# A change to a kernel

A Trainium2 kernel in raw Bass. Each change is traced through the code before it is run; then its result is given, and at the end why.

## The inputs

The reference program's inputs, by name, type and shape:

~~~text
x: float32 [3125, 128]
src: int32 [100000]
dst: int32 [100000]
edge_attr_3: float32 [100000, 3]
edge_weight: float32 [100000]
L0_gnn_W: float32 [128, 128]
L0_gnn_a_s: float32 [128]
L0_gnn_a_d: float32 [128]
L1_gnn_W_up0: float32 [32, 32]
L1_gnn_W_up1: float32 [32, 32]
L1_gnn_mlp_w0: float32 [8, 64]
L1_gnn_mlp_b0: float32 [64]
L1_gnn_mlp_w1: float32 [64, 64]
L1_gnn_mlp_b1: float32 [64]
L1_gnn_mlp_w2: float32 [64, 128]
L1_gnn_mlp_b2: float32 [128]
L1_gnn_W_out0: float32 [64, 32]
L1_gnn_W_out1: float32 [64, 32]
L2_gnn_W_l: float32 [128, 128]
L2_gnn_b_l: float32 [128]
L2_gnn_W_r: float32 [128, 128]
L2_gnn_ln_gamma: float32 [128]
L2_gnn_ln_beta: float32 [128]
L3_gnn_W1: float32 [128, 128]
L3_gnn_b1: float32 [128]
L3_gnn_W2: float32 [128, 128]
L3_gnn_b2: float32 [128]
L3_gnn_W3: float32 [128, 128]
L3_gnn_b3: float32 [128]
~~~

## The kernel

This version passes the check below. Parts that the changes do not touch are left out, as marked.

~~~python
from contextlib import ExitStack
import concourse.bass as bass
from concourse import mybir
F32 = mybir.dt.float32
F16 = mybir.dt.float16
BF16 = mybir.dt.bfloat16
I32 = mybir.dt.int32
ALU = mybir.AluOpType
ACT = mybir.ActivationFunctionType
AX = mybir.AxisListType.X
RMAX = bass.bass_isa.ReduceOp.max
P = 128
D = 128
N = 3125
NT = -(-N // P)
NP = NT * P
E = 100000
BLK = 512
CPB = BLK // P
NB = -(-E // BLK)
NC = NB * CPB
EP = NB * BLK
RP = NB // 2
NR = NT + 1
CEN = (NP + P) // 2
GT = 5
NG = NT // GT
GW = GT * P
HW = GW // 2
BANK = 512
MUL = 32
NBAS = 8
HID = 64
SEG = EP // (P // NBAS)
ZW = D + 2
SLOPE = 0.2
# ... lines 37 to 45 stand in the diff
    eng.wait_ge(sem, value)
    eng.sem_inc(carrier, 1)
class Memory:
    def __init__(self, nc, ctx, phase):
        self.nc, self.ctx, self.phase, self.numbers = nc, ctx, phase, []
    def sb(self, name, shape, dt=F32):
        return self.ctx.enter_context(self.nc.sbuf_tensor(f"{self.phase}_{name}", shape, dt))
    def ps(self, name, shape, dt=F32):
        return self.ctx.enter_context(self.nc.psum_tensor(f"{self.phase}_{name}", shape, dt))
    def sem(self, name):
        one = self.ctx.enter_context(self.nc.semaphore(f"{self.phase}_{name}"))
        self.numbers.append(one.num)
        return one
    def clear_at_exit(self):
        runs = []
        for num in sorted(self.numbers):
            if runs and runs[-1].stop == num:
                runs[-1] = range(runs[-1].start, num + 1)
            else:
                runs.append(range(num, num + 1))
        for run in runs:
            self.ctx.callback(self.nc.all_engine_barrier, sems_to_clear=run)
    def sems(self, names):
        return [self.sem(n) for n in names.split()]
class Steps:
    def __init__(self, eng, sem, carrier, base=0, per_turn=None):
        self.eng, self.sem, self.carrier, self.base, self.per_turn, self.n = eng, sem, carrier, base, per_turn, 0
    def done(self, ins):
        self.n += 1
        ins.then_inc(self.sem, 1)
    def wait(self):
        self.eng.wait_ge(self.sem, self.base + self.n)
    def wait_gated(self):
# ... lines 79 to 108 stand in the diff
        rad = sb("rad", [P, SEG])
        rad_in = sb("rad_in", [P, SEG])
        basis = sb("basis", [P, SEG])
        part = sb("part", [P, 1], I32)
        part4 = sb("part4", [P, 1], I32)
        centre = sb("centre", [P, 1])
        vec = sb("vec", [P, NC, 3])
        sq = sb("sq", [P, NC, 3])
        nrm = sb("nrm", [P, NC])
        inv = sb("inv", [P, NC])
# ... lines 119 to 134 stand in the diff
        block = ctx.enter_context(nc.Block())
        @block.sync
        def _(sp):
            sp.dma_start(w_oi[:, :], a["w0"]).then_inc(in_w, 16)
            sp.dma_start(wz[:, 0:D], a["w0T"]).then_inc(in_w, 16)
            sp.dma_start(a2[:, 0:1], a["a_s"]).then_inc(in_w, 16)
            sp.dma_start(a2[:, 1:2], a["a_d"]).then_inc(in_w, 16)
            sp.dma_start(dblk[:, :], a["dst_blk"]).then_inc(in_dst, 16)
            sp.dma_start(xT[:, :], a["xT"]).then_inc(in_x, 16)
            for k in range(NBAS):
                q = P // NBAS
                sp.dma_start(rad_in[k * q:(k + 1) * q, :], a["radius"]).then_inc(in_len, 16)
# ... lines 147 to 154 stand in the diff
            sp.dma_start(d["unit"], unit[:, :, :]).then_inc(stored, 16)
# ... lines 156 to 174 stand in the diff
            dve.wait_ge(in_dst, 16)
            dve.wait_ge(iotas, 1)
            c.done(nc.vector.tensor_copy(part_f[:, :], part[:, :]))
# ... lines 178 to 209 stand in the diff
                                            ps_z[i % 2][:, 0:(s1 - s0) * ZW])
# ... lines 211 to 244 stand in the diff
            c.done(nc.vector.tensor_tensor(sq[:, :, :], vec[:, :, :], vec[:, :, :], ALU.mult))
            c.wait()
            nc.vector.tensor_reduce(nrm[:, :], sq[:, :, :], AX, ALU.add).then_inc(sumsq, 1)
# ... lines 248 to 252 left out
            nc.vector.tensor_tensor(unit[:, :, :], vec[:, :, :],
                                    inv[:, :].rearrange("p (c o) -> p c o", o=1).to_broadcast([P, NC, 3]),
                                    ALU.mult).then_inc(unit_ready, 1)
            dve.wait_ge(exped, 1)
            nc.vector.scalar_tensor_tensor(basis[:, :], rad_in[:, :], 1.0, basis[:, :], ALU.is_le,
# ... lines 258 to 267 stand in the diff
            act.wait_ge(centre_ready, 1)
            nc.scalar.activation(rad[:, :], rad[:, :], ACT.Square, bias=centre[:, 0:1],
                                 scale=float(NBAS - 1)).then_inc(squared, 1)
            act.wait_ge(squared, 1)
            nc.scalar.activation(basis[:, :], rad[:, :], ACT.Exp, scale=-0.5).then_inc(exped, 1)
        @block.tensor
        def _(pe):
            pe.wait_ge(in_w, 64)
            nc.tensor.matmul(ps_v[:, 0:2], w_oi[:, :], a2[:, :], start=True, stop=True).then_inc(v_ready, 1)
            pe.wait_ge(wz_ready, 1)
            pe.wait_ge(in_x, 16)
            for i, (s0, s1) in enumerate(groups):
                if i >= 2:
                    pe.wait_ge(z_copied, i - 1)
                for s in range(s0, s1):
# ... lines 283 to 426 stand in the diff
        self.mv = mem.sb(f"{tag}_mv", [P, GT, 2])
        self.var = mem.sb(f"{tag}_var", [P, GT])
        self.std = mem.sb(f"{tag}_std", [P, GT])
        self.rstd = mem.sb(f"{tag}_rstd", [P, GT])
        self.var_ready, self.std_ready = mem.sem(f"{tag}_var_ready"), mem.sem(f"{tag}_std_ready")
        self.eps = eps
NORM_STEPS = 4
def norm_on_vector(nc, dve, c, nb, turn, src, dst):
    for r in range(GT):
        last = nc.vector.bn_stats(nb.stats[:, r, :], src[:, r, :])
# ... lines 437 to 439 left out
        last = nc.vector.bn_aggr(nb.mv[:, r, :], nb.stats[:, r, :])
# ... lines 441 to 447 left out
        last = nc.vector.tensor_scalar(dst[:, r, :], src[:, r, :], nb.mv[:, r, 0:1], nb.rstd[:, r:r + 1],
                                       ALU.subtract, ALU.mult)
# ... lines 450 to 453 left out
def attention(nc, a, d, keep, AT):
    with ExitStack() as ctx:
        mem = Memory(nc, ctx, "att")
        sb, ps, sem = mem.sb, mem.ps, mem.sem
# ... lines 458 to 466 left out
        up = sb("up", [P, D])
        den, rec = sb("den", [P, GT]), sb("rec", [P, GT])
        nb = NormBuffers(mem, "ln", LN_EPS)
        acc = ps("acc", [P, GT * BANK])
        px = ps("px", [P, 3 * BANK])
        acc_v = acc[:, :].rearrange("p (r c) -> p r c", c=BANK)
        carrier, chain, chain0 = mem.sems("carrier chain chain0")
        in_z, in_up, rows_c, rows_tp, rows_copied, rows_stored, in_rows, in_x = mem.sems(
            "in_z in_up rows_c rows_tp rows_copied rows_stored in_rows in_x")
        e_ready, q_done, p_ready, p_used, z_ready, up_ready, up_zero = mem.sems(
            "e_ready q_done p_ready p_used z_ready up_ready up_zero")
        acc_done, acc_free, x1_ready, x1t_ready, x1t_copied, tab_ready, tab_copied, stored = mem.sems(
            "acc_done acc_free x1_ready x1t_ready x1t_copied tab_ready tab_copied stored")
        table = d["table"].rearrange("(t p) f -> p t f", p=P)
# ... lines 481 to 483 left out
        block = ctx.enter_context(nc.Block())
# ... lines 485 to 488 left out
        def _(sp):
# ... lines 490 to 505 left out
        def _(pool):
            with pool.Fori(0, NG) as g:
                nc.gpsimd.dma_start(xg[:, :, :], x_v[:, bass.ds(g * GT, GT), :]).then_inc(in_x, 16)
                gate(pool, x1_ready, g + 1, carrier)
                nc.gpsimd.dma_start(x1_v[:, bass.ds(g * GT, GT), :], x1g[:, :, :]).then_inc(stored, 16)
                gate(pool, tab_copied, g + 1, carrier)
                nc.gpsimd.dma_start(table[:, bass.ds(g * GT, GT), :], xg[:, :, :]).then_inc(stored, 16)
                gate(pool, stored, 32 * (g + 1), carrier)
        @block.scalar
        def _(act):
            act.wait_ge(z_ready, 1)
            with act.Fori(0, NG) as g:
                gate(act, in_rows, 16 * (g + 1), carrier)
                with act.Fori(0, GT) as i:
                    for k in range(GT):
# ... lines 521 to 525 left out
                        nc.scalar.activation(e2[k % E2R][:, :], rows[:, 1, :], ACT.Exp,
                                             bias=es_low[:, bass.ds(s, 1)]).then_inc(e_ready, 1)
                norm_on_scalar(nc, act, nb, g)
        @block.vector
        def _(dve):
            c = Steps(dve, chain0, carrier)
            nc.vector.memset(up[:, :], 0.0).then_inc(up_zero, 1)
            dve.wait_ge(in_z, 16)
# ... lines 534 to 540 stand in the diff
            c.wait()
            c.done(nc.vector.tensor_scalar(ul[:, :], u[:, :], SLOPE, None, ALU.mult))
# ... lines 543 to 556 left out
            per_turn = 3 + NORM_STEPS
# ... lines 558 to 596 left out
                last = nc.tensor.transpose(px[0:NT, i * P:(i + 1) * P], row_c[:, i, :], keep["ident"][:, :])
# ... lines 598 to 617 left out
                    last = nc.tensor.transpose(px[:, r * P:(r + 1) * P], x1g[:, r, :], keep["ident"][:, :])
# ... lines 619 to 624 left out
def edge_messages(nc, a, d, keep):
    with ExitStack() as ctx:
        mem = Memory(nc, ctx, "edge")
        sb, ps, sem = mem.sb, mem.ps, mem.sem
        rng = keep["rng"]
        U = 2
        CPU = CPB // U
        iota = sb("iota", [P, NP], F16)
        src_i, dst_i, dst_c = sb("src_i", [P, NC], I32), sb("dst_i", [P, NC], I32), sb("dst_c", [P, NC])
# ... lines 634 to 636 left out
        w2 = sb("w2", [HID + 1, D])
# ... lines 638 to 648 left out
        carrier, chain, idx_copied, iotas, in_edges, in_w, in_unit, centred, scaled = mem.sems(
            "carrier chain idx_copied iotas in_edges in_w in_unit centred scaled")
        basis_in, h1p_ready, h1_ready, h2p_ready, h2_ready, w_ready = mem.sems(
            "basis_in h1p_ready h1_ready h2p_ready h2_ready w_ready")
        g_used, mid_ready, mid_used, acc_free, msg_copied, stored = mem.sems(
            "g_used mid_ready mid_used acc_free msg_copied stored")
        gathered = [[sem(f"gathered{u}{k}") for k in range(CPU)] for u in range(U)]
        mem.clear_at_exit()
        block = ctx.enter_context(nc.Block())
# ... lines 658 to 817 left out
SPLIT_STEPS = 4
def split_on_vector(nc, c, src, rest, tabs, g):
    hi, mid, lo = (t[:, bass.ds(g * GT, GT), :] for t in tabs)
# ... lines 821 to 839 left out
        mem = Memory(nc, ctx, "upd")
        sb, ps = mem.sb, mem.ps
        raw, wo = sb("raw", [P, 2, MUL]), sb("wo", [P, 2, D])
# ... lines 843 to 848 left out
        pt = ps("pt", [P, BANK])
        carrier, chain, chain0, in_w, in_msg, in_x, out_ready, x2_ready, stored, wo_ready = mem.sems(
            "carrier chain chain0 in_w in_msg in_x out_ready x2_ready stored wo_ready")
# ... lines 852 to 855 left out
        block = ctx.enter_context(nc.Block())
# ... lines 857 to 874 left out
        def _(act):
            act.wait_ge(deg_cut, 1)
            nc.scalar.activation(root[:, :], root[:, :], ACT.Sqrt).then_inc(rooted, 1)
            with act.Fori(0, NG) as g:
                norm_on_scalar(nc, act, nb, g)
# ... lines 880 to 882 left out
            c.done(nc.vector.tensor_scalar(root[:, :], keep["deg"][:, :], 1.0, None, ALU.max))
            c.wait()
            nc.vector.tensor_scalar(has[:, :], keep["deg"][:, :], 0.0, None, ALU.is_gt)
# ... lines 886 to 933 left out
        mem = Memory(nc, ctx, "sage")
        sb, ps = mem.sb, mem.ps
# ... lines 936 to 941 left out
        carrier, chain, in_w, in_x, agg_ready, agg_copied, xt_ready, xt_copied = mem.sems(
            "carrier chain in_w in_x agg_ready agg_copied xt_ready xt_copied")
        f_ready, p_free, f_sum, gelu_done, x3_ready, stored = mem.sems(
            "f_ready p_free f_sum gelu_done x3_ready stored")
        x2_v, x3_v = tiles_view(d["x2"]), tiles_view(d["x3"])
        mem.clear_at_exit()
        block = ctx.enter_context(nc.Block())
        @block.sync
        def _(sp):
            for dst, src in ((wl, "wlT"), (wr, "wrT")):
                sp.dma_start(dst[:, :], a[src]).then_inc(in_w, 16)
            for dst, src in ((bias, "bl"), (gamma, "gamma"), (beta, "beta")):
                sp.dma_start(dst[:, :], a[src].to_broadcast([P, D])).then_inc(in_w, 16)
            with sp.Fori(0, NG) as g:
                sp.dma_start(x2g[:, :, :], x2_v[:, bass.ds(g * GT, GT), :]).then_inc(in_x, 16)
                sp.wait_ge(x3_ready, g + 1)
                sp.dma_start(x3_v[:, bass.ds(g * GT, GT), :], y[:, :, :]).then_inc(stored, 16)
                gate(sp, stored, 16 * (g + 1), carrier)
        @block.scalar
        def _(act):
            with act.Fori(0, NG) as g:
                act.wait_ge(xt_ready, g + 1)
                nc.scalar.copy(flat(x2T[:, :, :]), px[:, 0:GW]).then_inc(xt_copied, 1)
                act.wait_ge(agg_ready, g + 1)
                nc.scalar.copy(flat(aggT[:, :, :]).rearrange("p (h c) -> p h c", h=2), halves(agg)
                               ).then_inc(agg_copied, 1)
                act.wait_ge(f_sum, g + 1)
                nc.scalar.activation(f[:, :, :], f[:, :, :], ACT.Gelu).then_inc(gelu_done, 1)
                norm_on_scalar(nc, act, nb1, g)
                norm_on_scalar(nc, act, nb2, g)
# ... lines 972 to 976 left out
            def over_tiles(v):
                return v[:, :].rearrange("p (o f) -> p o f", o=1).to_broadcast([P, GT, D])
# ... lines 979 to 1012 left out
                    last = nc.tensor.transpose(px[:, r * P:(r + 1) * P], x2g[:, r, :], keep["ident"][:, :])
# ... lines 1014 to 1025 left out
        mem = Memory(nc, ctx, "proj")
        sb, ps = mem.sb, mem.ps
        w = sb("w", [P, D])
        xg, xT, hg, rest = (sb(n, [P, GT, D]) for n in ("xg", "xT", "hg", "rest"))
        px, ph = ps("px", [P, 2 * BANK]), ps("ph", [P, 2 * BANK])
        carrier, chain, in_w, in_x, xt_ready, xt_copied, h_ready, h_split = mem.sems(
            "carrier chain in_w in_x xt_ready xt_copied h_ready h_split")
        x3_v = tiles_view(d["x3"])
        mem.clear_at_exit()
        block = ctx.enter_context(nc.Block())
        @block.sync
        def _(sp):
            sp.dma_start(w[:, :], a["g1"]).then_inc(in_w, 16)
            with sp.Fori(0, NG) as g:
                sp.dma_start(xg[:, :, :], x3_v[:, bass.ds(g * GT, GT), :]).then_inc(in_x, 16)
                gate(sp, xt_ready, g + 1, carrier)
        @block.scalar
        def _(act):
            with act.Fori(0, NG) as g:
                act.wait_ge(xt_ready, g + 1)
                nc.scalar.copy(flat(xT[:, :, :]), px[:, 0:GW]).then_inc(xt_copied, 1)
# ... lines 1047 to 1065 left out
                    last = nc.tensor.transpose(px[:, r * P:(r + 1) * P], xg[:, r, :], keep["ident"][:, :])
# ... lines 1067 to 1075 left out
        last = nc.vector.tensor_scalar(dst[:, r, :], src[:, r * P:(r + 1) * P],
                                       factor[:, bass.ds(g * GT + r, 1)], None, ALU.mult)
    c.done(last)
def gcn(nc, a, d, keep, layer, tabs, next_tabs, AT, out):
    final = next_tabs is None
    with ExitStack() as ctx:
        mem = Memory(nc, ctx, f"gcn{layer}")
        sb, ps = mem.sb, mem.ps
# ... lines 1084 to 1088 left out
        carrier, chain, in_w, in_row, in_x, agg_ready, agg_scaled, ht_ready, h_ready, done, out_ready, stored = mem.sems(
            "carrier chain in_w in_row in_x agg_ready agg_scaled ht_ready h_ready done out_ready stored")
        x3_v, out_v = tiles_view(d["x3"]), tiles_view(out)
        mem.clear_at_exit()
        block = ctx.enter_context(nc.Block())
# ... lines 1094 to 1108 left out
        def _(act):
            act.wait_ge(in_w, 16 if final else 32)
            with act.Fori(0, NG) as g:
                act.wait_ge(agg_scaled, g + 1)
                nc.scalar.activation(flat(hT[:, :, :]), flat(hT[:, :, :]), ACT.Identity if final else ACT.Relu,
                                     bias=b[:, 0:1]).then_inc(ht_ready, 1)
                if final:
                    norm_on_scalar(nc, act, nb, g)
        @block.vector
        def _(dve):
            per_turn = 1 + NORM_STEPS if final else 1 + SPLIT_STEPS
# ... lines 1120 to 1143 left out
        def _(pe):
            pe.wait_ge(in_w, 16 if final else 32)
            with pe.Fori(0, NG) as g:
# ... lines 1147 to 1149 left out
                for r in range(GT):
                    if final:
                        last = nc.tensor.transpose(ph[:, r * P:(r + 1) * P], hT[:, r, :], keep["ident"][:, :])
                    else:
                        last = nc.tensor.matmul(ph[:, r * P:(r + 1) * P], hT[:, r, :], w[:, :], start=True,
                                                stop=True, skip_group_check=True)
                last.then_inc(h_ready, 1)
def build(nc, a, out):
    def dram(name, shape, dt=F32):
# ... lines 1159 to 1165 stand in the diff
        "x3": dram("x3_d", (NP, D)), "dis": dram("dis_d", (1, NP)),
    }
    with ExitStack() as ctx:
        def sb(name, shape, dt=F32):
            return ctx.enter_context(nc.sbuf_tensor(name, shape, dt))
# ... lines 1171 to 1177 stand in the diff
        build_counts(nc, a, d, keep, AT)
        attention(nc, a, d, keep, AT)
# ... lines 1180 to 1189 left out
def kernel(**inputs):
# ... lines 1191 to 1202 left out
    dst = padded(v["dst"], EP, NP - 1)
    col = lambda w: w.reshape(-1, 1)
# ... lines 1205 to 1227 left out
~~~

## The check

Each version is built for the chip and then run in the instruction-level simulator with its race detector on. The run must end, and the outputs must be finite and agree with the reference within bounds. A version can fail by a data race, a semaphore race, a deadlock, NaN or inf, wrong values, a read of memory that it has not written, or a refusal by the build. The simulator fills memory that was never written with NaN and refuses most reads of bytes that still belong to an earlier tile.

## Change 1, to the kernel above

~~~diff
--- before.py
+++ after.py
@@ -37,9 +37,13 @@
 LN_EPS = 1e-5
 TINY = 1e-30
 A_BANKS = -(-NP // BANK)
-SLICE = NP // CPB
 LEAST = 3
-TGROUPS = [(0, 7), (7, 13), (13, 19), (19, 25)]
+CPG = 2
+NGRAN = NC // CPG
+GPB = CPB // CPG
+WIN = 16
+NW = NP // WIN
+RW = NT * WIN
 def bank_cols(b):
     return b * BANK, min(NP, (b + 1) * BANK)
 def gate(eng, sem, value, carrier):
@@ -79,30 +83,86 @@
         gate(self.eng, self.sem, self.base + self.n, self.carrier)
     def close(self):
         assert self.n == self.per_turn, self.n
-def load_range(eng, rng, t):
-    lo = eng.value_load(rng[0:1, bass.ds(t, 1)], min_val=0, max_val=NB - LEAST)
-    n = eng.value_load(rng[0:1, bass.ds(t + NR, 1)], min_val=LEAST, max_val=NB)
-    cum = eng.value_load(rng[0:1, bass.ds(t + 2 * NR, 1)], min_val=0, max_val=NB * NR)
+def load_range(eng, rng, t, count=NR, last=NB, least=LEAST):
+    lo = eng.value_load(rng[0:1, bass.ds(t, 1)], min_val=0, max_val=last - least)
+    n = eng.value_load(rng[0:1, bass.ds(t + count, 1)], min_val=least, max_val=last)
+    cum = eng.value_load(rng[0:1, bass.ds(t + 2 * count, 1)], min_val=0, max_val=last * count)
     return lo, n, cum
+class RangeBuffers:
+    def __init__(self, mem, tag, count, pieces, width, total, least):
+        self.count, self.pieces, self.width, self.total, self.least = count, pieces, width, total, least
+        self.low, self.high = mem.sb(f"{tag}_low", [RP, pieces]), mem.sb(f"{tag}_high", [RP, pieces])
+        self.begin, self.end = mem.sb(f"{tag}_begin", [RP, count]), mem.sb(f"{tag}_end", [RP, count])
+        self.up, self.down = mem.sb(f"{tag}_up", [RP, pieces]), mem.sb(f"{tag}_down", [RP, pieces])
+        self.act1, self.act2 = (mem.sb(f"{tag}_act{i}", [RP, count, pieces]) for i in (1, 2))
+        self.scan = [mem.sb(f"{tag}_scan{i}", [1, count]) for i in range(2)]
+        self.out = mem.sb(f"{tag}_out", [1, 3 * count])
+    def number(self, nc):
+        for t, step, n, base, mult in ((self.begin, self.width, self.count, 0, 0),
+                                       (self.end, self.width, self.count, self.width, 0),
+                                       (self.up, 1, self.pieces, 1, self.pieces),
+                                       (self.down, -1, self.pieces, self.total, -self.pieces)):
+            nc.gpsimd.iota(t[:, :], pattern=[[step, n]], base=base, channel_multiplier=mult,
+                           allow_small_or_imprecise_dtypes=True)
+    def extremes(self, nc, c, dst, ext):
+        pieces = dst[:, :].rearrange("p (b e) -> p b e", b=self.pieces)
+        nc.vector.tensor_reduce(self.low[:, :], pieces, AX, ALU.min)
+        c.done(nc.vector.tensor_reduce(self.high[:, :], pieces, AX, ALU.max))
+        c.wait()
+        shape = [RP, self.count, self.pieces]
+        def each_run(v):
+            return v[:, :].rearrange("p (o b) -> p o b", o=1).to_broadcast(shape)
+        def each_piece(v):
+            return v[:, :].rearrange("p (t o) -> p t o", o=1).to_broadcast(shape)
+        a1, a2 = self.act1[:, :, :], self.act2[:, :, :]
+        nc.vector.tensor_tensor(a1, each_run(self.low), each_piece(self.end), ALU.is_lt)
+        c.done(nc.vector.tensor_tensor(a2, each_run(self.high), each_piece(self.begin), ALU.is_ge))
+        c.wait()
+        c.done(nc.vector.tensor_tensor(a1, a1, a2, ALU.mult))
+        for i, number in enumerate((self.down, self.up)):
+            c.wait()
+            c.done(nc.vector.tensor_tensor(a2, a1, each_run(number), ALU.mult))
+            c.wait()
+            c.done(nc.vector.tensor_reduce(ext[:, i * self.count:(i + 1) * self.count], a2, AX, ALU.max))
+        c.wait()
+    def table(self, nc, c, ext, table):
+        count, total = self.count, float(self.total)
+        lo, n, cum = (self.out[:, i * count:(i + 1) * count] for i in range(3))
+        c.done(nc.vector.tensor_scalar(lo, ext[:, 0:count], -1.0, total, ALU.mult, ALU.add))
+        c.wait()
+        c.done(nc.vector.tensor_scalar(lo, lo, total - self.least, None, ALU.min))
+        c.wait()
+        c.done(nc.vector.tensor_tensor(n, ext[:, count:2 * count], lo, ALU.subtract))
+        c.wait()
+        c.done(nc.vector.tensor_scalar(n, n, float(self.least), None, ALU.max))
+        c.wait()
+        nc.vector.memset(self.scan[0][:, 0:1], 0.0)
+        c.done(nc.vector.tensor_copy(self.scan[0][:, 1:count], n[:, 0:count - 1]))
+        c.wait()
+        step, k = 1, 0
+        while step < count:
+            src, dst = self.scan[k % 2], self.scan[(k + 1) % 2]
+            nc.vector.tensor_copy(dst[:, 0:step], src[:, 0:step])
+            c.done(nc.vector.tensor_tensor(dst[:, step:count], src[:, step:count], src[:, 0:count - step], ALU.add))
+            c.wait()
+            step, k = 2 * step, k + 1
+        c.done(nc.vector.tensor_copy(cum, self.scan[k % 2][:, :]))
+        c.wait()
+        c.done(nc.vector.tensor_copy(table[:, :], self.out[:, :]))
 def prepare(nc, a, d, keep):
     with ExitStack() as ctx:
         mem = Memory(nc, ctx, "prep")
         sb, ps, sem = mem.sb, mem.ps, mem.sem
         dblk = sb("dblk", [RP, 2 * BLK], I32)
-        bmin, bmax = sb("bmin", [RP, 2]), sb("bmax", [RP, 2])
-        t_lo, t_hi = sb("t_lo", [RP, NR]), sb("t_hi", [RP, NR])
-        b_up, b_down = sb("b_up", [RP, 2]), sb("b_down", [RP, 2])
-        act1, act2 = sb("act1", [RP, NR, 2]), sb("act2", [RP, NR, 2])
-        ext = sb("ext", [RP, 2 * NR])
-        ext_all = sb("ext_all", [RP, 2 * NR])
-        scan = [sb(f"scan{i}", [1, NR]) for i in range(2)]
-        rng_f = sb("rng_f", [1, 3 * NR])
+        tiles = RangeBuffers(mem, "tiles", NR, 2, P, NB, LEAST)
+        wins = RangeBuffers(mem, "wins", NW, 2 * GPB, WIN, NGRAN, 1)
+        ext, ext_all = sb("ext", [RP, 2 * (NR + NW)]), sb("ext_all", [RP, 2 * (NR + NW)])
+        wins_i = sb("wins_i", [1, 3 * NW], I32)
+        es2, es2_all, es_inv = sb("es2", [P, 2]), sb("es2_all", [P, 2]), sb("es_inv", [P, 1])
         w_oi = sb("w_oi", [P, D])
         wz = sb("wz", [P, ZW])
         a2 = sb("a2", [P, 2])
-        vs_rep = sb("vs_rep", [P, P])
         xT = sb("xT", [P, NP])
-        es_row, es_shift = sb("es_row", [P, NP]), sb("es_shift", [P, NP])
         part_f = sb("part_f", [P, 1])
         cols = sb("cols", [P, P])
         z = sb("z", [P, NT, ZW])
@@ -119,16 +179,15 @@
         unit = sb("unit", [P, NC, 3])
         ps_v = ps("ps_v", [P, BANK])
         ps_z = [ps(f"ps_z{i}", [P, BANK]) for i in range(2)]
-        ps_e = [ps(f"ps_e{i}", [P, BANK]) for i in range(2)]
         carrier = sem("carrier")
         in_dst, in_w, in_x, in_len, in_vec = (sem(n) for n in ("in_dst", "in_w", "in_x", "in_len", "in_vec"))
         iotas, chain, extremes, reduced = (sem(n) for n in ("iotas", "chain", "extremes", "reduced"))
-        v_ready, wz_ready, z_ready, z_copied, es_ready, es_copied = (
-            sem(n) for n in ("v_ready", "wz_ready", "z_ready", "z_copied", "es_ready", "es_copied"))
+        v_ready, wz_ready, z_ready, z_copied, es_ready, es_reduced = (
+            sem(n) for n in ("v_ready", "wz_ready", "z_ready", "z_copied", "es_ready", "es_reduced"))
+        wins_ready = sem("wins_ready")
         centre_ready, clipped, squared, exped, sumsq, rooted, basis_ready, unit_ready, z_all, stored = (
             sem(n) for n in ("centre_ready", "clipped", "squared", "exped", "sumsq", "rooted", "basis_ready",
                              "unit_ready", "z_all", "stored"))
-        shifted = sem("shifted")
         ZB = 3
         groups = [(s, min(NT, s + ZB)) for s in range(0, NT, ZB)]
         mem.clear_at_exit()
@@ -147,8 +206,8 @@
             sp.dma_start(vec[:, :, :], a["vec"]).then_inc(in_vec, 16)
             sp.wait_ge(z_all, 1)
             sp.dma_start(d["z"], z[:, :, :]).then_inc(stored, 16)
-            sp.wait_ge(shifted, 1)
-            sp.dma_start(d["es_row"], es_shift[0:1, :]).then_inc(stored, 16)
+            sp.wait_ge(wins_ready, 1)
+            sp.dma_start(d["wins"], wins_i[:, :]).then_inc(stored, 16)
             sp.wait_ge(basis_ready, 1)
             sp.dma_start(d["basis_pk"], basis[:, :]).then_inc(stored, 16)
             sp.wait_ge(unit_ready, 1)
@@ -156,19 +215,15 @@
             sp.wait_ge(stored, 64)
         @block.gpsimd
         def _(pool):
-            nc.gpsimd.iota(t_lo[:, :], pattern=[[P, NR]], base=0, channel_multiplier=0,
-                           allow_small_or_imprecise_dtypes=True)
-            nc.gpsimd.iota(t_hi[:, :], pattern=[[P, NR]], base=P, channel_multiplier=0,
-                           allow_small_or_imprecise_dtypes=True)
-            nc.gpsimd.iota(b_up[:, :], pattern=[[1, 2]], base=1, channel_multiplier=2,
-                           allow_small_or_imprecise_dtypes=True)
-            nc.gpsimd.iota(b_down[:, :], pattern=[[-1, 2]], base=NB, channel_multiplier=-2,
-                           allow_small_or_imprecise_dtypes=True)
+            for r in (tiles, wins):
+                r.number(nc)
             nc.gpsimd.iota(cols[:, :], pattern=[[1, P]], base=0, channel_multiplier=0,
                            allow_small_or_imprecise_dtypes=True)
             nc.gpsimd.iota(part[:, :], pattern=[[0, 1]], base=0, channel_multiplier=1).then_inc(iotas, 1)
             pool.wait_ge(extremes, 1)
             nc.gpsimd.partition_all_reduce(ext_all[:, :], ext[:, :], RP, RMAX).then_inc(reduced, 1)
+            pool.wait_ge(es_ready, 1)
+            nc.gpsimd.partition_all_reduce(es2_all[:, :], es2[:, :], P, RMAX).then_inc(es_reduced, 1)
         @block.vector
         def _(dve):
             c = Steps(dve, chain, carrier)
@@ -178,32 +233,12 @@
             c.done(nc.vector.tensor_scalar(part4[:, :], part[:, :], 4, None, ALU.arith_shift_right))
             c.wait()
             nc.vector.tensor_scalar(centre[:, :], part4[:, :], -1.0, None, ALU.mult).then_inc(centre_ready, 1)
-            for ident in (keep["ident"], keep["ident_bf"]):
-                c.done(nc.vector.tensor_scalar(ident[:, :], cols[:, :], part_f[:, 0:1], None, ALU.is_equal))
+            c.done(nc.vector.tensor_scalar(keep["ident"][:, :], cols[:, :], part_f[:, 0:1], None, ALU.is_equal))
             dve.wait_ge(v_ready, 1)
-            c.done(nc.vector.tensor_copy(wz[:, D:ZW], ps_v[:, 0:2]))
-            c.wait()
-            nc.vector.tensor_copy(vs_rep[:, :], wz[:, D:D + 1].to_broadcast([P, P])).then_inc(wz_ready, 1)
-            dv = dblk[:, :].rearrange("p (b e) -> p b e", b=2)
-            nc.vector.tensor_reduce(bmin[:, :], dv, AX, ALU.min)
-            c.done(nc.vector.tensor_reduce(bmax[:, :], dv, AX, ALU.max))
-            c.wait()
-            def over_tiles(v):
-                return v[:, :].rearrange("p (o b) -> p o b", o=1).to_broadcast([RP, NR, 2])
-            def over_blocks(v):
-                return v[:, :].rearrange("p (t o) -> p t o", o=1).to_broadcast([RP, NR, 2])
-            nc.vector.tensor_tensor(act1[:, :, :], over_tiles(bmin), over_blocks(t_hi), ALU.is_lt)
-            c.done(nc.vector.tensor_tensor(act2[:, :, :], over_tiles(bmax), over_blocks(t_lo), ALU.is_ge))
-            c.wait()
-            c.done(nc.vector.tensor_tensor(act1[:, :, :], act1[:, :, :], act2[:, :, :], ALU.mult))
-            c.wait()
-            c.done(nc.vector.tensor_tensor(act2[:, :, :], act1[:, :, :], over_tiles(b_down), ALU.mult))
-            c.wait()
-            c.done(nc.vector.tensor_reduce(ext[:, 0:NR], act2[:, :, :], AX, ALU.max))
-            c.wait()
-            c.done(nc.vector.tensor_tensor(act2[:, :, :], act1[:, :, :], over_tiles(b_up), ALU.mult))
-            c.wait()
-            nc.vector.tensor_reduce(ext[:, NR:2 * NR], act2[:, :, :], AX, ALU.max).then_inc(extremes, 1)
+            nc.vector.tensor_copy(wz[:, D:ZW], ps_v[:, 0:2]).then_inc(wz_ready, 1)
+            tiles.extremes(nc, c, dblk, ext[:, 0:2 * NR])
+            wins.extremes(nc, c, dblk, ext[:, 2 * NR:2 * (NR + NW)])
+            dve.sem_inc(extremes, 1)
             for i, (s0, s1) in enumerate(groups):
                 dve.wait_ge(z_ready, i + 1)
                 ins = nc.vector.tensor_copy(z[:, s0:s1, :].rearrange("p t w -> p (t w)"),
@@ -211,34 +246,26 @@
                 ins.then_inc(z_copied, 1)
             dve.wait_ge(z_copied, len(groups))
             dve.sem_inc(z_all, 1)
+            nc.vector.tensor_reduce(es2[:, 0:1], z[:, :, D], AX, ALU.max)
+            c.done(nc.vector.tensor_reduce(es2[:, 1:2], z[:, :, D], AX, ALU.min))
+            c.wait()
+            nc.vector.tensor_scalar(es2[:, 1:2], es2[:, 1:2], -1.0, None, ALU.mult).then_inc(es_ready, 1)
             dve.wait_ge(reduced, 1)
-            lo, n, cum = (rng_f[:, i * NR:(i + 1) * NR] for i in range(3))
-            c.done(nc.vector.tensor_scalar(lo, ext_all[0:1, 0:NR], -1.0, float(NB), ALU.mult, ALU.add))
-            c.wait()
-            c.done(nc.vector.tensor_scalar(lo, lo, float(NB - LEAST), None, ALU.min))
-            c.wait()
-            c.done(nc.vector.tensor_tensor(n, ext_all[0:1, NR:2 * NR], lo, ALU.subtract))
-            c.wait()
-            c.done(nc.vector.tensor_scalar(n, n, float(LEAST), None, ALU.max))
-            c.wait()
-            nc.vector.memset(scan[0][:, 0:1], 0.0)
-            c.done(nc.vector.tensor_copy(scan[0][:, 1:NR], n[:, 0:NR - 1]))
-            c.wait()
-            step, k = 1, 0
-            while step < NR:
-                src, dst = scan[k % 2], scan[(k + 1) % 2]
-                nc.vector.tensor_copy(dst[:, 0:step], src[:, 0:step])
-                c.done(nc.vector.tensor_tensor(dst[:, step:NR], src[:, step:NR], src[:, 0:NR - step], ALU.add))
-                c.wait()
-                step, k = 2 * step, k + 1
-            c.done(nc.vector.tensor_copy(cum, scan[k % 2][:, :]))
-            c.wait()
-            c.done(nc.vector.tensor_copy(keep["rng"][:, :], rng_f[:, :]))
-            dve.wait_ge(es_copied, A_BANKS)
-            c.done(nc.vector.tensor_reduce(keep["es_min"][:, :], es_row[:, :], AX, ALU.min))
-            c.wait()
-            nc.vector.tensor_scalar(es_shift[:, :], es_row[:, :], keep["es_min"][:, 0:1], None,
-                                    ALU.subtract).then_inc(shifted, 1)
+            tiles.table(nc, c, ext_all[0:1, 0:2 * NR], keep["rng"])
+            wins.table(nc, c, ext_all[0:1, 2 * NR:2 * (NR + NW)], wins_i)
+            c.wait()
+            dve.sem_inc(wins_ready, 1)
+            dve.wait_ge(es_reduced, 1)
+            c.done(nc.vector.tensor_scalar(keep["es_min"][:, :], es2_all[:, 1:2], -1.0, None, ALU.mult))
+            c.done(nc.vector.tensor_scalar(keep["es_range"][:, :], es2_all[:, 0:1], es2_all[:, 1:2], TINY, ALU.add,
+                                           ALU.max))
+            c.wait()
+            c.done(nc.vector.reciprocal(es_inv[:, :], keep["es_range"][:, :]))
+            c.wait()
+            c.done(nc.vector.tensor_scalar(keep["score"][:, :], z[:, :, D], keep["es_min"][:, 0:1],
+                                           es_inv[:, 0:1], ALU.subtract, ALU.mult))
+            c.wait()
+            c.done(nc.vector.tensor_scalar(keep["score"][:, :], keep["score"][:, :], 1.0, None, ALU.min))
             dve.wait_ge(in_len, 16 * NBAS)
             nc.vector.tensor_scalar(rad[:, :], rad_in[:, :], 0.0, 1.0, ALU.max, ALU.min).then_inc(clipped, 1)
             dve.wait_ge(in_vec, 16)
@@ -258,10 +285,6 @@
                                            ALU.mult).then_inc(basis_ready, 1)
         @block.scalar
         def _(act):
-            for b in range(A_BANKS):
-                c0, c1 = bank_cols(b)
-                act.wait_ge(es_ready, b + 1)
-                nc.scalar.copy(es_row[:, c0:c1], ps_e[b % 2][:, 0:c1 - c0]).then_inc(es_copied, 1)
             act.wait_ge(sumsq, 1)
             nc.scalar.activation(nrm[:, :], nrm[:, :], ACT.Sqrt).then_inc(rooted, 1)
             act.wait_ge(clipped, 1)
@@ -283,144 +306,149 @@
                     last = nc.tensor.matmul(ps_z[i % 2][:, (s - s0) * ZW:(s - s0 + 1) * ZW],
                                             xT[:, s * P:(s + 1) * P], wz[:, :], start=True, stop=True)
                 last.then_inc(z_ready, 1)
+def build_counts(nc, a, d, keep, AT):
+    with ExitStack() as ctx:
+        mem = Memory(nc, ctx, "count")
+        sb, ps = mem.sb, mem.ps
+        rng = sb("rng", [1, 3 * NW], I32)
+        ints = sb("ints", [P, NP], I32)
+        src_i, dst_i, t1, t2 = (ints[:, i * NC:(i + 1) * NC] for i in range(4))
+        l_key, r_key = sb("l_key", [P, NC]), sb("r_key", [P, NC])
+        iota_l, iota_r = sb("iota_l", [P, P], F16), sb("iota_r", [P, RW], F16)
+        win_key = sb("win_key", [P, NW])
+        zero_l, zero_r, ones = sb("zero_l", [P, P], BF16), sb("zero_r", [P, RW], BF16), sb("ones", [P, P], BF16)
+        L = [sb(f"L{k}", [P, P], BF16) for k in range(CPG)]
+        R = [sb(f"R{k}", [P, RW], BF16) for k in range(CPG)]
+        best = sb("best", [P, NP])
+        deg_t = sb("deg_t", [NT, P])
+        deg_row = ints[0:1, :].bitcast(F32)
+        acc = [ps(f"acc{i}", [P, BANK]) for i in range(2)]
+        pd = ps("pd", [P, 2 * BANK])
+        pt = ps("pt", [P, 2 * BANK])
+        carrier, iotas, constants, in_edges, in_rng, chain, oh_ready, oh_free, win_done, win_copied, all_copied = mem.sems(
+            "carrier iotas constants in_edges in_rng chain oh_ready oh_free win_done win_copied all_copied")
+        deg_ready, deg_copied, deg_stored, deg_in, deg_tp, folded, best_tp, best_used = mem.sems(
+            "deg_ready deg_copied deg_stored deg_in deg_tp folded best_tp best_used")
+        mem.clear_at_exit()
+        block = ctx.enter_context(nc.Block())
+        @block.sync
+        def _(sp):
+            sp.dma_start(src_i, a["src"]).then_inc(in_edges, 16)
+            sp.dma_start(dst_i, a["dst"]).then_inc(in_edges, 16)
+            sp.dma_start(rng[:, :], d["wins"]).then_inc(in_rng, 16)
+            sp.wait_ge(deg_copied, A_BANKS)
+            sp.dma_start(d["deg"], deg_row[:, :]).then_inc(deg_stored, 16)
+            sp.wait_ge(deg_stored, 16)
+            sp.dma_start(deg_t[:, :], d["deg"].rearrange("o (t p) -> (o t) p", p=P)).then_inc(deg_in, 16)
+        @block.gpsimd
+        def _(pool):
+            nc.gpsimd.iota(iota_l[:, :], pattern=[[1, P]], base=0, channel_multiplier=0,
+                           allow_small_or_imprecise_dtypes=True)
+            nc.gpsimd.iota(iota_r[:, :], pattern=[[1, RW]], base=0, channel_multiplier=0,
+                           allow_small_or_imprecise_dtypes=True)
+            nc.gpsimd.iota(win_key[:, :], pattern=[[P, NW]], base=0, channel_multiplier=0,
+                           allow_small_or_imprecise_dtypes=True).then_inc(iotas, 1)
+        @block.vector
+        def _(dve):
+            c = Steps(dve, chain, carrier)
+            nc.vector.memset(zero_l[:, :], 0.0)
+            nc.vector.memset(zero_r[:, :], 0.0)
+            nc.vector.memset(ones[:, :], 1.0).then_inc(constants, 1)
+            dve.wait_ge(in_edges, 32)
+            c.done(nc.vector.tensor_scalar(t1, src_i, 7, 4, ALU.arith_shift_right,
+                                           ALU.logical_shift_left))
+            c.done(nc.vector.tensor_scalar(t2, dst_i, WIN - 1, None, ALU.bitwise_and))
+            c.wait()
+            c.done(nc.vector.tensor_tensor(r_key[:, :], t1, t2, ALU.add))
+            c.wait()
+            c.done(nc.vector.tensor_scalar(t1, dst_i, 4, 7, ALU.arith_shift_right,
+                                           ALU.logical_shift_left))
+            c.done(nc.vector.tensor_scalar(t2, src_i, P - 1, None, ALU.bitwise_and))
+            c.wait()
+            c.done(nc.vector.tensor_tensor(l_key[:, :], t1, t2, ALU.add))
+            c.wait()
+            dve.wait_ge(iotas, 1)
+            dve.sem_inc(oh_free, CPG)
+            gate(dve, in_rng, 16, carrier)
+            with dve.Fori(0, NW) as w:
+                lo, n, cum = load_range(dve, rng, w, NW, NGRAN, 1)
+                with dve.Fori(0, n) as j:
+                    for k in range(CPG):
+                        col = nc.s_assert_within((lo + j) * CPG + k, 0, NC - 1)
+                        dve.wait_ge(oh_free, (cum + j) * CPG + k + 1)
+                        nc.vector.tensor_scalar(L[k][:, :], iota_l[:, :], win_key[:, bass.ds(w, 1)],
+                                                l_key[:, bass.ds(col, 1)], ALU.add, ALU.is_equal)
+                        nc.vector.tensor_scalar(R[k][:, :], iota_r[:, :], r_key[:, bass.ds(col, 1)], None,
+                                                ALU.is_equal).then_inc(oh_ready, 1)
+            dve.wait_ge(all_copied, 1)
+            c.done(nc.vector.tensor_scalar(best[:, :], AT[:, 0, :], keep["score"][:, 0:1], None, ALU.min))
+            for s in range(1, NT):
+                c.wait()
+                c.done(nc.vector.scalar_tensor_tensor(best[:, :], AT[:, s, :], keep["score"][:, s:s + 1],
+                                                      best[:, :], ALU.min, ALU.max))
+            c.wait()
+            dve.sem_inc(folded, 1)
+            for g in range(NG):
+                dve.wait_ge(best_tp, g + 1)
+                nc.vector.tensor_reduce(keep["es_max"][:, g * GT:(g + 1) * GT],
+                                        pt[:, 0:GW].rearrange("p (t s) -> p t s", s=P), AX,
+                                        ALU.max).then_inc(best_used, 1)
+            dve.wait_ge(deg_tp, 1)
+            nc.vector.tensor_copy(keep["deg"][:, :], pd[:, 0:NT])
+        @block.scalar
+        def _(act):
+            act.sem_inc(win_copied, 2)
+            with act.Fori(0, NW // 2) as w2:
+                for i in range(2):
+                    w = w2 * 2 + i
+                    act.wait_ge(win_done, w + 1)
+                    nc.scalar.copy(AT[:, :, bass.ds(w * WIN, WIN)],
+                                   acc[i][:, 0:RW].rearrange("p (s w) -> p s w", w=WIN)).then_inc(win_copied, 1)
+            act.wait_ge(win_copied, NW + 2)
+            act.sem_inc(all_copied, 2)
+            for b in range(A_BANKS):
+                c0, c1 = bank_cols(b)
+                act.wait_ge(deg_ready, b + 1)
+                nc.scalar.copy(deg_row[:, c0:c1], pd[0:1, (b % 2) * BANK:(b % 2) * BANK + c1 - c0]
+                               ).then_inc(deg_copied, 1)
+        @block.tensor
+        def _(pe):
+            def mark(i, start):
+                return nc.tensor.matmul(acc[i][:, 0:RW], zero_l[:, :], zero_r[:, :], start=start, stop=True,
+                                        skip_group_check=True)
+            gate(pe, in_rng, 16, carrier)
+            gate(pe, constants, 1, carrier)
+            with pe.Fori(0, NW // 2) as w2:
+                for i in range(2):
+                    w = w2 * 2 + i
+                    lo, n, cum = load_range(pe, rng, w, NW, NGRAN, 1)
+                    gate(pe, win_copied, w + 1, carrier)
+                    mark(i, True)
+                    with pe.Fori(0, n) as j:
+                        for k in range(CPG):
+                            pe.wait_ge(oh_ready, (cum + j) * CPG + k + 1)
+                            nc.tensor.matmul(acc[i][:, 0:RW], L[k][:, :], R[k][:, :], start=False, stop=True,
+                                             skip_group_check=True).then_inc(oh_free, 1)
+                    mark(i, False).then_inc(win_done, 1)
+            pe.wait_ge(all_copied, 2)
             for b in range(A_BANKS):
                 c0, c1 = bank_cols(b)
                 if b >= 2:
-                    pe.wait_ge(es_copied, b - 1)
-                nc.tensor.matmul(ps_e[b % 2][:, 0:c1 - c0], vs_rep[:, :], xT[:, c0:c1], start=True,
-                                 stop=True).then_inc(es_ready, 1)
-def build_counts(nc, a, d, keep, AT):
-    with ExitStack() as ctx:
-        mem = Memory(nc, ctx, "count")
-        sb, ps, sem = mem.sb, mem.ps, mem.sem
-        rng, es_max, deg = keep["rng"], keep["es_max"], keep["deg"]
-        es_row = sb("es_row", [P, NP])
-        iota = sb("iota", [P, NP + P], F16)
-        src_c, dst_c = sb("src_c", [P, NC]), sb("dst_c", [P, NC])
-        oh_src = [sb(f"oh_src{i}", [P, NP], BF16) for i in range(2)]
-        oh_dst = [sb(f"oh_dst{i}", [P, P], BF16) for i in range(2)]
-        A_sb = sb("A_sb", [P, NP], BF16)
-        mask = sb("mask", [P, SLICE], BF16)
-        slice_max = sb("slice_max", [P, CPB])
-        bank_sum = sb("bank_sum", [P, NT * A_BANKS])
-        ident = keep["ident_bf"]
-        A_ps = ps("A_ps", [P, A_BANKS * BANK])
-        T_ps = ps("T_ps", [P, 2 * BANK], BF16)
-        raw = oh_src[0][:, 0:2 * NC].bitcast(I32)
-        raw2 = oh_src[1][:, 0:2 * NC].bitcast(I32)
-        carrier = sem("carrier")
-        in_scores = sem("in_scores")
-        in_edges, iotas, centred, oh_ready, oh_free = (
-            sem(n) for n in ("in_edges", "iotas", "centred", "oh_ready", "oh_free"))
-        a_copied, at_ready, at_copied, scored, chain = (
-            sem(n) for n in ("a_copied", "at_ready", "at_copied", "scored", "chain"))
-        mem.clear_at_exit()
-        block = ctx.enter_context(nc.Block())
-        RING = 2
-        @block.sync
-        def _(sp):
-            sp.dma_start(es_row[:, :], d["es_row"].to_broadcast([P, NP])).then_inc(in_scores, 16)
-            sp.dma_start(raw, a["src"]).then_inc(in_edges, 16)
-            sp.dma_start(raw2, a["dst"]).then_inc(in_edges, 16)
-        @block.gpsimd
-        def _(pool):
-            nc.gpsimd.iota(iota[:, :], pattern=[[1, NP + P]], base=-CEN, channel_multiplier=0,
-                           allow_small_or_imprecise_dtypes=True).then_inc(iotas, 1)
-        def one_hot(dve, b, q, k, t):
-            c = nc.s_assert_within(b * CPB + k, 0, NC - 1)
-            dve.wait_ge(oh_free, q * CPB + k + 1)
-            nc.vector.tensor_scalar(oh_src[k % RING][:, :], iota[:, 0:NP], src_c[:, bass.ds(c, 1)], None,
-                                    ALU.is_equal)
-            nc.vector.tensor_scalar(oh_dst[k % RING][:, :], iota[:, bass.ds(t * P, P)],
-                                    dst_c[:, bass.ds(c, 1)], None, ALU.is_equal).then_inc(oh_ready, 1)
-        @block.vector
-        def _(dve):
-            dve.wait_ge(in_edges, 32)
-            nc.vector.tensor_scalar(src_c[:, :], raw, float(-CEN), None, ALU.add)
-            nc.vector.tensor_scalar(dst_c[:, :], raw2, float(-CEN), None, ALU.add).then_inc(centred, 1)
-            dve.wait_ge(centred, 1)
-            dve.wait_ge(iotas, 1)
-            dve.wait_ge(in_scores, 16)
-            dve.sem_inc(oh_free, RING)
-            lo, n, cum = load_range(dve, rng, 0)
-            for j in range(2):
-                for k in range(CPB):
-                    one_hot(dve, lo + j, cum + j, k, 0)
-            with dve.Fori(0, NT) as t:
-                lo, n, cum = load_range(dve, rng, t)
-                with dve.Fori(2, n) as j:
-                    for k in range(CPB):
-                        one_hot(dve, lo + j, cum + j, k, t)
-                lo, n, cum = load_range(dve, rng, t + 1)
-                for k in range(CPB):
-                    one_hot(dve, lo, cum, k, t + 1)
-                gate(dve, a_copied, A_BANKS * (t + 1), carrier)
-                c = Steps(dve, chain, carrier, base=t * (2 * CPB + 1), per_turn=2 * CPB + 1)
-                for k in range(CPB):
-                    one_hot(dve, lo + 1, cum + 1, k, t + 1)
-                    cols = slice(k * SLICE, (k + 1) * SLICE)
-                    c.done(nc.vector.tensor_scalar(mask[:, :], A_sb[:, cols], 1.0, None, ALU.min))
-                    c.wait_gated()
-                    c.done(nc.vector.tensor_tensor_reduce(out=mask[:, :], in0=mask[:, :], in1=es_row[:, cols],
-                                                          scale=1.0, scalar=0.0, op0=ALU.mult, op1=ALU.max,
-                                                          accum_out=slice_max[:, k:k + 1]))
-                    c.wait_gated()
-                c.done(nc.vector.tensor_reduce(es_max[:, bass.ds(t, 1)], slice_max[:, :], AX, ALU.max))
-                c.wait_gated()
-                c.close()
-                dve.sem_inc(scored, 1)
-            dve.wait_ge(a_copied, NT * A_BANKS)
-            nc.vector.tensor_reduce(deg[:, :], bank_sum[:, :].rearrange("p (t b) -> p t b", b=A_BANKS), AX, ALU.add)
-        @block.scalar
-        def _(act):
-            act.sem_inc(at_copied, 1)
-            act.sem_inc(scored, 1)
-            with act.Fori(0, NT) as t:
-                lo, n, cum = load_range(act, rng, t)
-                gate(act, oh_free, (cum + n) * CPB + RING, carrier)
-                for b in range(A_BANKS):
-                    if b == 0:
-                        gate(act, scored, t + 1, carrier)
-                    c0, c1 = bank_cols(b)
-                    nc.scalar.activation(A_sb[:, c0:c1], A_ps[:, c0:c1], ACT.Copy,
-                                         accum_out=bank_sum[:, bass.ds(t * A_BANKS + b, 1)]).then_inc(a_copied, 1)
-                for g, (s0, s1) in enumerate(TGROUPS):
-                    act.wait_ge(at_ready, t * len(TGROUPS) + g + 1)
-                    nc.scalar.copy(AT[:, s0:s1, bass.ds(t * P, P)],
-                                   T_ps[:, 0:(s1 - s0) * P].rearrange("p (s d) -> p s d", d=P)
-                                   ).then_inc(at_copied, 1)
-        @block.tensor
-        def _(pe):
-            def chunk(q, k, first=False, t_done=None):
-                pe.wait_ge(oh_ready, q * CPB + k + 1)
-                for b in range(A_BANKS):
-                    c0, c1 = bank_cols(b)
-                    if first and t_done is not None:
-                        pe.wait_ge(a_copied, t_done * A_BANKS + b + 1)
-                    last = nc.tensor.matmul(A_ps[:, c0:c1], oh_dst[k % RING][:, :], oh_src[k % RING][:, c0:c1],
-                                            start=first, stop=True, skip_group_check=True)
-                last.then_inc(oh_free, 1)
-            for j in range(2):
-                for k in range(CPB):
-                    chunk(j, k, first=(j == 0 and k == 0))
-            with pe.Fori(0, NT) as t:
-                lo, n, cum = load_range(pe, rng, t)
-                with pe.Fori(2, n) as j:
-                    for k in range(CPB):
-                        chunk(cum + j, k)
-                for k in range(CPB):
-                    chunk(cum + n, k, first=(k == 0), t_done=t)
-                    for g in ([k - 1] if k < CPB - 1 else [k - 1, k]):
-                        if g < 0:
-                            continue
-                        s0, s1 = TGROUPS[g]
-                        pe.wait_ge(at_copied, t * len(TGROUPS) + g + 1)
-                        for s in range(s0, s1):
-                            last = nc.tensor.transpose(T_ps[:, (s - s0) * P:(s - s0 + 1) * P],
-                                                       A_sb[:, s * P:(s + 1) * P], ident[:, :])
-                        last.then_inc(at_ready, 1)
-                for k in range(CPB):
-                    chunk(cum + n + 1, k)
+                    pe.wait_ge(deg_copied, b - 1)
+                for s in range(NT):
+                    last = nc.tensor.matmul(pd[:, (b % 2) * BANK:(b % 2) * BANK + c1 - c0], ones[:, :],
+                                            AT[:, s, c0:c1], start=s == 0, stop=s == NT - 1)
+                last.then_inc(deg_ready, 1)
+            pe.wait_ge(deg_in, 16)
+            nc.tensor.transpose(pd[:, 0:NT], deg_t[:, :], keep["ident"][0:NT, 0:NT]).then_inc(deg_tp, 1)
+            pe.wait_ge(folded, 1)
+            for g in range(NG):
+                if g:
+                    pe.wait_ge(best_used, g)
+                for r in range(GT):
+                    last = nc.tensor.transpose(pt[:, r * P:(r + 1) * P], best[:, (g * GT + r) * P:(g * GT + r + 1) * P],
+                                               keep["ident"][:, :])
+                last.then_inc(best_tp, 1)
 class NormBuffers:
     def __init__(self, mem, tag, eps):
         self.stats = mem.sb(f"{tag}_stats", [P, GT, 6])
@@ -534,7 +562,8 @@
             nc.vector.tensor_copy(es[:, :], z[:, :, D])
             nc.vector.tensor_scalar(es_low[:, :], z[:, :, D], SLOPE, None, ALU.mult)
             nc.vector.tensor_copy(ed[:, :], z[:, :, D + 1])
-            c.done(nc.vector.tensor_scalar(u[:, :], keep["es_max"][:, :], keep["es_min"][:, 0:1], None, ALU.add))
+            c.done(nc.vector.tensor_scalar(u[:, :], keep["es_max"][:, :], keep["es_range"][:, 0:1],
+                                           keep["es_min"][:, 0:1], ALU.mult, ALU.add))
             c.wait()
             nc.vector.memset(z[:, :, D:D + 1], 1.0)
             c.done(nc.vector.tensor_tensor(u[:, :], u[:, :], ed[:, :], ALU.add))
@@ -1159,7 +1188,7 @@
         return nc.dram_tensor(name, shape, dt, kind="Internal").ap()
     basis = dram("basis_d", (NBAS, EP))
     d = {
-        "z": dram("z_d", (P, NT, ZW)), "es_row": dram("es_row_d", (1, NP)),
+        "z": dram("z_d", (P, NT, ZW)), "deg": dram("deg_d", (1, NP)), "wins": dram("wins_d", (1, 3 * NW), I32),
         "basis": basis, "basis_pk": basis.rearrange("k (s e) -> (k s) e", e=SEG),
         "unit": dram("unit_d", (P, NC, 3)), "rows": dram("rows_d", (2, NP)), "x1": dram("x1_d", (NP, D)),
         "table": dram("table_d", (NP, D)), "msg": dram("msg_d", (P, NT, 2, P)), "x2": dram("x2_d", (NP, D)),
@@ -1171,7 +1200,8 @@
         keep = {
             "rng": sb("rng", [1, 3 * NR], I32), "es_min": sb("es_min", [P, 1]), "es_max": sb("es_max", [P, NT]),
             "deg": sb("deg", [P, NT]), "dis": sb("dis", [P, NT]), "inv_deg": sb("inv_deg", [P, NT]),
-            "ident": sb("ident", [P, P]), "ident_bf": sb("ident_bf", [P, P], BF16),
+            "ident": sb("ident", [P, P]), "score": sb("score", [P, NT]),
+            "es_range": sb("es_range", [P, 1]),
         }
         prepare(nc, a, d, keep)
         AT = sb("AT", [P, NT, NP], BF16)
~~~

### Trace

1. Hunks in order.
 - Constants: SLICE and TGROUPS go; CPG=2, NGRAN=392, GPB=2, WIN=16, NW=200, RW=400 come.
 - `load_range` takes count, last and least. `RangeBuffers` holds the old range arithmetic.
 - prepare buffers: tiles and wins ranges, wider `ext`, `wins_i`, `es2`, `es2_all`, `es_inv`; `vs_rep`, `es_row`, `es_shift` and `ps_e` go.
 - prepare semaphores: `es_reduced` and `wins_ready` replace `es_copied` and `shifted`.
 - prepare sync, Pool, Vector, Scalar and PE: wins store, second all-reduce, score, no es row.
 - `build_counts` is rewritten: `acc`, `pd`, `pt`, `ints`, L, R, `best`, `deg_t`.
 - attention: `u` is now es_max * es_range + es_min.
 - build: DRAM `deg` and `wins`, keep `score` and `es_range`; `ident_bf` goes.

2. Constants. NT=25, NP=3200, NB=196, NC=784, NR=26, RP=98, A_BANKS=7. A granule is two columns, 256 edges. For wins, `pieces`=4 splits the 1024 entries of `dblk` into 256 each, so partition p holds granules 4p to 4p+3. The host layout of `a["src"]` is in left-out lines; the printed `dblk` shape and the unchanged `[P, NC]` shape give no conflict.

3. Range arithmetic. `down` has base 392 and multiplier -4, hence 392-i; `up` is i+1. The largest `down` gives lo=392-(392-i)=i, the first active granule, and n=up-lo counts through the last. An empty window gives ext 0, lo=min(392,391)=391, n=max(-391,1)=1; its granule 391 matches no key and adds zero. For tiles the arguments (196, pieces 2, LEAST 3) reproduce the old iotas. The final scan copy lands in `cum`, then `table` is copied after a `c.wait()`.

4. Could `ext` be reduced before its last write? `extremes` ends with `c.wait()`, and only then comes `dve.sem_inc(extremes, 1)`. Each reuse of `a2` lies between waits. `low` carries no increment, but it precedes `high` on the strictly FIFO Vector queue, whose increment is waited on. Closed.

5. Prepare cycle check. Pool waits extremes, then es_ready. Vector increments extremes, copies z in 9 groups, increments es_ready, and only then waits `reduced` and later `es_reduced`. PE needs wz_ready, incremented before the extremes. `wz[:, 0:D]` is covered by in_w 64. No cycle. Stores are z, wins, basis, unit: 4*16=64, matching `sp.wait_ge(stored, 64)`. `wins_ready` follows a `c.wait()` after the wins table.

6. Score. `es2_all` holds max and -min. es_min is -(-min); es_range is max(max-min, TINY). Both `c.done` results are waited on before the reciprocal, and again before score. z is only read by Vector and the store DMA. Score lies in 0 to 1 and 1/TINY is 1e30, finite.

7. Count keys. `t1=(src>>7)<<4`, `t2=dst&15`, so r_key is at most 24*16+15=399. Then `t1=(dst>>4)<<7`, `t2=src&127`, so l_key is at most 199*128+127=25599. `c.wait()` separates the r_key read of t1 from its rewrite. `ints` has 3200 columns, and four slices use 3136. Iotas to 399 are exact in F16; the Vector computes in fp32 by the Trainium skill's VectorE page, so equality is exact. Shift pairs and the and-operation are on int32; the add writes fp32 below 2^24.

8. Matmul meaning. Out[m,n] sums L[e,m]R[e,n]: m is src low and n=s*16+dst low. The copy views 400 columns as (s, w) into `AT[:, :, w*16:w*16+16]`. Windows 0 to 199 cover all 3200 columns for all 25 s, so AT has no unwritten bytes.

9. One-hot ring. `oh_free` starts at 2. Chunk 0 waits 1, chunk 1 waits 2, chunk 2 waits 3, which needs chunk 0's matmul. A middle chunk q needs q-1 matmuls, thus q-2 is complete before slot q%2 is reused. `cum` counts granules and CPG is even, so k equals q%2. PE waits `oh_ready` q+1, incremented after R, behind L. Both engines read the same n and cum, so the last chunk matches too.

10. Could Scalar read a PSUM bank being written? PE gates win_copied at w+1: w=0 and w=1 pass on the initial 2; w=2 needs 3, meaning window 0 was copied; w=199 needs 200, meaning window 197. Scalar waits win_done w+1, incremented by the closing zero matmul, and matmuls complete in order. The opening mark has start=True over columns 0:400, so has_written bits are cleared and every element is set before start=False adds. `acc0` and `acc1` are separate banks.

11. Constants reach PE through `gate(pe, constants, 1, carrier)`; the increment sits on the third memset in FIFO. `rng` reaches both value_load users through `in_rng`. Scalar loads no range. Column bounds: (391+0)*2+1=783, legal; rng index at most 199+400=599.

12. Degree. Scalar waits win_copied 202=200 copies+2, then all_copied goes to 2; Vector waits 1 and PE 2, met by the same increment. Group b uses `pd` bank b%2; b=2 waits deg_copied 1. The last group covers 3072:3200. `deg_row` overlies src_i to t2 on partition 0: their Vector reads precede oh_ready, PE, win_done and the Scalar copy. Store waits 7, load waits deg_stored 16, PE waits deg_in 16. The transpose of [25,128] with a 25x25 identity gives [128,25] in bank 0, whose last copy preceded the store.

13. Fold. min(AT, score) is score where an edge exists and 0 elsewhere; max over s is waited on between every pair. Transposes of five 128-column blocks fit pt as four in one bank and one in the next. Vector reads 640 columns after best_tp, and PE waits best_used before rewriting. The reduce gives es_max[d,t] for five turns. Vector's order best_tp then deg_tp agrees with PE, which issues deg_tp first.

14. Attention. Max of (es-min)/range times range plus min returns the former value up to rounding; a node without edges gets es_min, as before. The shift is only a softmax reference as far as printed lines show. Both scalars are fp32.

15. Space in the count phase: AT 160000, ints 12800, keys 6272, best 12800, rng 2400, the rest about 5800, keep about 1500: near 201600 bytes against about 212,800. PSUM is 6 banks of 8. Prepare is smaller than it was apart from about 15 KiB of range buffers, without AT. Other uses of `ident_bf` or `es_row` are not printed; the visible later transposes use `keep["ident"]`.

16. Nothing found fails. The riskiest new access is PE's write into `acc[i]` against Scalar's copy, closed by `gate(pe, win_copied, w + 1, carrier)`; next is `deg_row` over `ints`, closed by the oh_ready to win_done chain. What remains are builder limits that cannot be read here, such as the large declared bound on `cum`. The forecast is a pass.

Verdict before the run: it passes the check (chance of passing: 83 in 100).

### Result

The version passed the check.

## Why change 1 passed

A near version failed with a data race:

~~~text
RaceCondition: Single-core race (core 0)
READ(count_zero_r) without proper synchronization with prior op WRITE(count_zero_r) which is DVE instruction #91, but this READ is only synchronized with DVE instructions through #89.
Prior Instruction I-346 : DVE Memset out=[dt.uint32@count_zero_r_set:[[200, 128], [1, 200]]] mode=Const constant=0 
Current Instruction I-630 :  PE Matmult out=[dt.float32@count_acc0_set:[[512, 128], [1, 400]]] in=[dt.bfloat16@count_zero_r_set:[[400, 128], [1, 400]], dt.bfloat16@count_zero_l_set:[[128, 128], [1, 128]]] start_tensor_calc=True stop_tensor_calc=True tile_size=(128, 128) tile_position=(0, 0) 
~~~

From that version to this one:

~~~diff
--- before.py
+++ after.py
@@ -326,6 +326,6 @@
         pd = ps("pd", [P, 2 * BANK])
         pt = ps("pt", [P, 2 * BANK])
-        carrier, iotas, in_edges, in_rng, chain, oh_ready, oh_free, win_done, win_copied, all_copied = mem.sems(
-            "carrier iotas in_edges in_rng chain oh_ready oh_free win_done win_copied all_copied")
+        carrier, iotas, constants, in_edges, in_rng, chain, oh_ready, oh_free, win_done, win_copied, all_copied = mem.sems(
+            "carrier iotas constants in_edges in_rng chain oh_ready oh_free win_done win_copied all_copied")
         deg_ready, deg_copied, deg_stored, deg_in, deg_tp, folded, best_tp, best_used = mem.sems(
             "deg_ready deg_copied deg_stored deg_in deg_tp folded best_tp best_used")
@@ -354,5 +354,5 @@
             nc.vector.memset(zero_l[:, :], 0.0)
             nc.vector.memset(zero_r[:, :], 0.0)
-            nc.vector.memset(ones[:, :], 1.0)
+            nc.vector.memset(ones[:, :], 1.0).then_inc(constants, 1)
             dve.wait_ge(in_edges, 32)
             c.done(nc.vector.tensor_scalar(t1, src_i, 7, 4, ALU.arith_shift_right,
@@ -418,4 +418,5 @@
                                         skip_group_check=True)
             gate(pe, in_rng, 16, carrier)
+            gate(pe, constants, 1, carrier)
             with pe.Fori(0, NW // 2) as w2:
                 for i in range(2):
~~~

The version holds because PE's first read of the zero tiles is ordered behind the Vector writes. `mark(i, True)` runs before any `oh_ready` wait. Its other gates do not cover the memsets: `in_rng` counts a DMA that Vector does not start, and `win_copied` begins at 2 through `act.sem_inc(win_copied, 2)`. Only `gate(pe, constants, 1, carrier)` makes PE wait for Vector there.

`constants` rises on the third memset, `ones`. The skill's PSUM page calls the VectorE queue strict FIFO, so `zero_l` and `zero_r` are written by then.

The near version lacks the semaphore, the increment and the gate. Its message names the pair: I-346, the DVE memset of `count_zero_r` (DVE instruction #91), and I-630, a PE matmul with `start_tensor_calc=True` into `count_acc0`, which is the opening mark of the even windows. PE was synchronized with DVE only through #89. The deciding rule, in line with the message and the skill's overview, is that engines run independently and a cross-engine read has to be ordered behind the write, here by PE's wait on an increment that Vector makes on a memset at or after the producing one.

Later `mark` calls come behind `oh_ready`, whose increments follow the memsets on Vector. The `ones` matmuls come behind `all_copied`, which follows the same chain. So the opening mark of the first window is the exposed place. Wrong sums from stale zero tiles on a chip: not run.

The trace in hindsight. The forecast was right. Step 11 decided it: it names `gate(pe, constants, 1, carrier)` and the increment on the third memset. It closed the place briefly, and step 16 ranked the `acc[i]` and `deg_row` accesses above it, though the near version broke here.
Step 15 is false in "about 15 KiB of range buffers". The two `RangeBuffers` take 1,176 + 12,064 = 13,240 bytes per partition; with `ext`, `ext_all` and `wins_i` the sum is 19,256. The removed `es_row`, `es_shift` and `vs_rep` free 26,112, so space still closes.
Steps 2, 14 and 15 rested partly on left-out lines: the host edge layout, later uses of `u`, and uses of the removed names. The pass settles these for this check, along with the doubt over the bound on `cum`.

To carry over. When a rewrite adds constant tiles that one engine memsets and another reads, find the reader's first use and what orders it behind the memset: a wait before it that counts an increment on the memset or on a later compute instruction of the same engine, or an increment made behind a wait or an explicit drain that covers the memset, or a draining barrier between the two. Waits on a DMA that was started without a wait for the memset, waits already met by the pre-fill of an engine that has not waited for the memset, and waits placed after that first use, do not cover it.
